# A change to a kernel

A Trainium2 kernel in raw Bass. Each change is traced through the code before it is run; then its result is given, and at the end why.

## The inputs

The reference program's inputs, by name, type and shape:

~~~text
L0_attn_x: float32 [4, 1024, 512]
L0_attn_Wq_down: float32 [512, 192]
L0_attn_q_norm_w: float32 [192]
L0_attn_Wq_up: float32 [192, 2048]
L0_attn_Wq_pe: float32 [192, 1024]
L0_attn_Wkv_down: float32 [512, 128]
L0_attn_kv_norm_w: float32 [128]
L0_attn_Wkv_up: float32 [128, 2048]
L0_attn_Wk_pe: float32 [512, 64]
L0_attn_k_pe_norm_w: float32 [64]
L0_attn_Wo: float32 [2048, 512]
L0_ffn_weight: float32 [512, 512]
L0_ffn_rram_variation: float32 [512, 512]
~~~

## The kernel

This version passes the check below. Parts that the changes do not touch are left out, as marked.

~~~python
from contextlib import ExitStack
import numpy as np
import concourse.bass as bass
from concourse import mybir
F32 = mybir.dt.float32
F32R = mybir.dt.float32r
BF16 = mybir.dt.bfloat16
ALU = mybir.AluOpType
ACT = mybir.ActivationFunctionType
AX_X = mybir.AxisListType.X
NB = 4
NT = 8
NG = 4
# ... lines 14 to 20 stand in the diff
class Line:
    def __init__(self, ctx, nc, name):
        self.sem = ctx.enter_context(nc.semaphore(name))
        self.value = 0
class Task:
    def __init__(self, engine, waits, issue, line, step, after, busy, lag, key):
        self.engine, self.issue, self.line, self.step = engine, issue, line, step
        self.waits = [w for w in waits if w is not None]
        self.after = [w for w in after if w is not None]
        self.busy, self.lag, self.key = busy, lag, key
        self.token = None
class Queues:
    ENGINES = ("tensor", "vector", "scalar", "gpsimd", "sync")
    HOP = {"tensor": 197, "vector": 130, "scalar": 150, "gpsimd": 165, "sync": 100}
    TO_TENSOR = 60
    def __init__(self):
        self.tasks = []
        self.key = 0
    def put(self, engine, waits, issue, line=None, step=1, after=(), busy=100, lag=0, key=None):
        t = Task(engine, waits, issue, line, step, after, busy, lag,
                 (self.key if key is None else key, len(self.tasks)))
        self.tasks.append(t)
        return t
    def order(self):
        left, users = {}, {}
        for t in self.tasks:
            needs = set(t.waits) | set(t.after)
            left[t] = len(needs)
            for w in needs:
                users.setdefault(w, []).append(t)
        open_ = {e: [t for t in self.tasks if t.engine == e and not left[t]] for e in self.ENGINES}
        free = {e: 0.0 for e in self.ENGINES}
        when = {t: 0.0 for t in self.tasks}
        out = {e: [] for e in self.ENGINES}
        for _ in self.tasks:
            at, e = min((max(free[e], min(when[t] for t in open_[e])), e) for e in self.ENGINES if open_[e])
            t = min((t for t in open_[e] if when[t] <= at), key=lambda t: t.key)
            open_[e].remove(t)
            free[e] = at + t.busy
            out[e].append(t)
            if t.line is not None:
                t.line.value += t.step
                t.token = (t.line.sem, t.line.value)
            for u in users.get(t, ()):
                same = t.engine == u.engine and t not in u.waits
                when[u] = max(when[u], free[e] + (0 if same else t.lag + self.HOP[e] + (self.TO_TENSOR if u.engine == "tensor" else 0)))
# ... lines 67 to 70 left out
    def play(self, tasks, eng):
        met = {}
        for t in tasks:
            for w in t.waits:
                sem, value = w.token
                if met.get(id(sem), 0) < value:
                    eng.wait_ge(sem, value)
# ... lines 78 to 81 left out
            if t.line is not None:
                last.then_inc(t.line.sem, t.step)
# ... lines 84 to 101 left out
def dve(n):
    return 69 + 1.04 * n
def dve2(n):
    return 130 + 0.52 * n
def act(n, extra=0):
    return 52 + 0.832 * n + extra
def mm(*cols):
    return sum(n / 2.4 for n in cols)
class Memory:
    def __init__(self, ctx, nc):
# ... lines 112 to 127 left out
        self.rope = own("rope", [128, NT, 2, 64])
        self.WB = own("WB", [128, 2, WBLOB], F32R)
        self.H = own("H", [128, 4, NT * 128], F32R)
        self.L = own("L", [128, 4, NT * 128], F32R)
        self.V = own("V", [128, NT, 256], F32R)
# ... lines 133 to 136 left out
        self.R1 = own("R1", [128, 2, 4, 64])
        self.R2 = own("R2", [128, 2, 4, 64])
        self.QS = own("QS", [128, 2, 4, 2, 64], F32R)
# ... lines 140 to 145 left out
        ctx.enter_context(nc.sbuf_tensor("map", [128, (at - start) // 4], F32))
        self.banks = [ctx.enter_context(nc.psum_tensor(f"bank{i}", [128, 1024], F32)) for i in range(4)]
    def over(self, name, base, at, shape, dt=F32):
        return self.nc.alloc_sbuf_tensor_at(name, shape, dt, offset=self.place[base] + 4 * at)
def token_parts(t, H, L, V, h_v, v_v):
    c = slice(t % NT * 128, (t % NT + 1) * 128)
    out = []
    for a in range(2):
        out.append((H[:, a:4:2, c].bitcast(F32), h_v[t, :, 0:2, a, :]))
        out.append((L[:, a:4:2, c].bitcast(F32), h_v[t, :, 2:4, a, :]))
    out.append((V[:, t % NT, :].bitcast(F32), v_v[t, :, 1024:1280]))
    return out
def prepare(nc, ctx, q, A, sh, hscr, oscr, wscr):
    def sb(name, shape, dt=F32):
        return ctx.enter_context(nc.sbuf_tensor(name, shape, dt))
    def line(name):
        return Line(ctx, nc, "p_" + name)
    put = q.put
    over = sh.over
    wdh = over("wdh", "P", 0, [128, 4, 384], F32R)
    wdl = over("wdl", "P", 1536, [128, 4, 384], F32R)
    wfh = over("wfh", "P", 3072, [128, 4, 512], F32R)
    wfl = over("wfl", "P", 5120, [128, 4, 512], F32R)
    tmp = over("tmp", "P", 7168, [128, 768], F32R)
    pa = over("pa", "P", 7936, [128, 256])
    XH = over("XH", "QH", 0, [128, 2, 512], F32R)
    XL = over("XL", "QH", 1024, [128, 2, 512], F32R)
    XQ = over("XQ", "QL", 0, [128, 2, 512], F32R)
    XN = over("XN", "QL", 1024, [128, 2, 512])
    X = over("X", "QP", 0, [128, 8, 512])
    XG = over("XG", "PH", 0, [128, 2, 512], BF16)
    kv = over("kv", "PH", 512, [128, 2, 256])
    pbw = over("pbw", "PL", 0, [128, 256])
    KR = over("KR", "PL", 256, [128, 3, 3, 64])
    junk = over("junk", "PL", 832, [128, 192])
    CR = over("CR", "ACC", 0, [128, 8, 384])
    OP = over("OP", "ACC", 3072, [128, 2, 512])
    HT = over("HT", "YH", 0, [128, 3, 1280], F32R)
    fw = over("fw", "H", 0, [128, 4, 512])
    fr = over("fr", "H", 2048, [128, 4, 512])
# ... lines 186 to 191 stand in the diff
    tq = over("tq", "L", 3072, [128, 1024])
    ident, rope, H, L, V, WB = sh.ident, sh.rope, sh.H, sh.L, sh.V, sh.WB
    maskf = sb("maskf", [128, 128])
    nw = sb("nw", [128, 384])
    eps = sb("eps", [128, 2])
# ... lines 197 to 202 stand in the diff
    pX, pD, (pF, pC), pW = ([b[:, 0:512], b[:, 512:1024]] for b in sh.banks)
    l_sq = line("sq")
    ld_i = line("ld_i")
    ld_c = line("ld_c")
    ld_f = line("ld_f")
    ld_d = line("ld_d")
    ld_w = line("ld_w")
    ld_wo = line("ld_wo")
    st_w = [line("st_w0"), line("st_w1")]
    ld_x = [line(f"ld_x{i}") for i in range(8)]
    st_h = [line(f"st_h{i}") for i in range(3)]
    st_o = [line(f"st_o{i}") for i in range(2)]
    l_eps, l_nw, l_wdh, l_wdl, l_fw0, l_fw1, l_fw2, l_fw = (line(n) for n in (
        "eps", "nw", "wdh", "wdl", "fw0", "fw1", "fw2", "fw"))
    l_st, l_xn, l_xt, l_xh, l_xl, l_xq = (line(n) for n in ("st", "xn", "xt", "xh", "xl", "xq"))
    l_d, l_f, l_cr, l_o, l_ss, l_cn, l_kp, l_ct, l_hh, l_hl, l_vv = (
        line(n) for n in ("d", "f", "cr", "o", "ss", "cn", "kp", "ct", "hh", "hl", "vv"))
    l_k = line("k")
    l_wt, l_we, l_wc, l_wm, l_wh, l_wl = (line(n) for n in ("wt", "we", "wc", "wm", "wh", "wl"))
    x_tok = {}
    def dma(waits, dst, src, ln, after=()):
        return put("sync", waits, lambda e: e.dma_start(dst, src), ln, 16, after=after,
                   busy=60 + dst.size() / 90, lag=2000)
    def load_x(t, waits):
        x_tok[t] = dma(waits, X[:, t % 8, :], A["x"][t // NT, (t % NT) * 128:(t % NT + 1) * 128, :],
                       ld_x[t % 8])
    q.key = -10
    id_ld = put("scalar", [], lambda e: e.dma_start(ident[:, :], A["ident"]), ld_i, 16, busy=60, lag=2500)
    for t in range(4):
        load_x(t, [])
    d_ld = None
    for lo, n, w in ((0, 192, "Wq_down"), (192, 128, "Wkv_down"), (320, 64, "Wk_pe")):
        d_ld = dma([], wd[:, :, lo:lo + n], A[w].rearrange("(c p) n -> p c n", p=128), ld_d, [d_ld])
    c_ld = None
    for dst, src in (
# ... lines 238 to 240 left out
        (rope[:, :, :, :], A["rope"].rearrange("(n p) a d -> p n a d", p=128)),
        (maskf[:, :], A["mask"]),
    ):
        c_ld = put("scalar", [], lambda e, d=dst, s=src: e.dma_start(d, s), ld_c, 16, after=[c_ld], busy=60,
                   lag=9000)
    f_ld = None
    for dst, w in ((fw, "weight"), (fr, "rram")):
        f_ld = dma([], dst[:, :, :], A[w].rearrange("(c p) n -> p c n", p=128), ld_f, [f_ld])
    for t in range(4, 8):
        load_x(t, [])
    put("gpsimd", [], lambda e: e.memset(eps[:, 0:1], LN_EPS), l_eps)
    for dst, src in ((sh.identb, ident), (sh.identr, ident), (sh.maskb, maskf)):
        consts = put("gpsimd", [id_ld, c_ld], lambda e, d=dst, s=src: e.tensor_copy(d[:, :], s[:, :]), l_k, busy=500)
    eps_t = put("gpsimd", [], lambda e: e.memset(eps[:, 1:2], RMS_EPS), l_eps)
    put("scalar", [eps_t], lambda e: e.activation(junk[:, 0:1], eps[:, 0:1], ACT.Sqrt), l_sq, busy=1500, key=-20)
    nwq = put("vector", [c_ld], lambda e: e.tensor_scalar(nw[:, 0:192], nw[:, 0:192], SCALE, None, ALU.mult),
              l_nw)
    wd_hi = put("scalar", [d_ld], lambda e: e.activation(wdh[:, :, :], wd[:, :, :], ACT.Copy), l_wdh,
                busy=act(1536))
    wd_lo = put("vector", [wd_hi], lambda e: e.tensor_tensor(wdl[:, :, :], wd[:, :, :], wdh[:, :, :],
                                                             ALU.subtract), l_wdl, busy=dve(1536))
    q.key = 0.5
    ternary = []
    for c in range(4):
        g = ternary[c - 2] if c >= 2 else None
        a = put("vector", [f_ld, g], lambda e, c=c: e.tensor_scalar(
            FT[:, c % 2, :], fw[:, c, :], -0.2, -0.6, ALU.is_lt, ALU.mult), l_fw, busy=dve2(512))
        b = put("vector", [f_ld], lambda e, c=c: e.tensor_scalar(
            fw[:, c, :], fw[:, c, :], 0.2, 0.6, ALU.is_gt, ALU.mult), l_fw, busy=dve2(512), after=[a])
        b = put("vector", [a, b], lambda e, c=c: e.tensor_tensor(
            fw[:, c, :], fw[:, c, :], FT[:, c % 2, :], ALU.add), l_fw, busy=dve(512))
        ternary.append(put("vector", [b], lambda e, c=c: e.tensor_tensor(
            fr[:, c, :], fr[:, c, :], fw[:, c, :], ALU.add), l_fw, busy=dve(512)))
    w_free = [None, None]
    w_turn = 0
    for c in range(4):
        bank = pW[w_turn % 2]
        def tr(e, c=c, bank=bank):
            for o in range(4):
                m = e.transpose(bank[:, o * 128:(o + 1) * 128], fr[:, o, c * 128:(c + 1) * 128], ident[:, :])
            return m
        t = put("tensor", ternary + [id_ld, w_free[w_turn % 2]], tr, l_fw1, busy=440)
        h = put("scalar", [t], lambda e, c=c, bank=bank: e.activation(
            wfh[:, c, :], bank[:, :], ACT.Copy, scale=-0.5), l_fw2, busy=act(512))
        f_done = w_free[w_turn % 2] = put("vector", [h], lambda e, c=c, bank=bank: e.scalar_tensor_tensor(
            out=wfl[:, c, :], in0=bank[:, :], scalar=-0.5, in1=wfh[:, c, :], op0=ALU.mult,
            op1=ALU.subtract), l_fw, busy=dve(560))
        w_turn += 1
    T = NB * NT
# ... lines 290 to 301 stand in the diff
        a = put("vector", [y], lambda e: e.tensor_tensor(s[:, 3, :], s[:, 2, :], s[:, 2, :], ALU.mult), l_st,
                busy=busy)
        a = put("vector", [a, v], lambda e: e.tensor_tensor(s[:, 3, :], s[:, 3, :], s[:, 1, :], ALU.mult), l_st,
                busy=busy)
        a = put("vector", [a], lambda e: e.tensor_scalar(s[:, 3, :], s[:, 3, :], -0.5, 1.5, ALU.mult, ALU.add),
                l_st, busy=busy)
        return put("vector", [a], lambda e: e.tensor_tensor(s[:, 4, :], s[:, 2, :], s[:, 3, :], ALU.mult), l_st,
                   busy=busy)
    def stats(quad):
        m = quad % 2
        for k in range(4):
            t = 4 * quad + k
            a = put("vector", [x_tok[t], bn.get(t - 4)], lambda e, t=t, k=k: e.bn_stats(
                ST[:, k, :], X[:, t % 8, :]), l_st, busy=600)
# ... lines 316 to 327 stand in the diff
            for c in range(4):
                m = e.transpose(bank[:, c * 128:(c + 1) * 128], XN[:, t % 2, c * 128:(c + 1) * 128], ident[:, :])
            return m
        xt[t] = put("tensor", [xn[t], id_ld, xq.get(t - 2), xl.get(t - 2)], tr, l_xt, busy=440)
        xh[t] = put("scalar", [xt[t], dmm.get(t - 2)], lambda e: e.activation(
            XH[:, t % 2, :], bank[:, :], ACT.Copy), l_xh, busy=act(512))
        g = put("vector", [xh[t]], lambda e: e.tensor_scalar(
            XG[:, t % 2, :], bank[:, :], 0.33, None, ALU.is_gt), l_xq, busy=dve(512))
        xq[t] = put("vector", [g, xh[t], fmm.get(t - 2)], lambda e: e.scalar_tensor_tensor(
            out=XQ[:, t % 2, :], in0=bank[:, :], scalar=-0.33, in1=XG[:, t % 2, :], op0=ALU.is_lt,
            op1=ALU.subtract), l_xq, busy=dve(512))
        xl[t] = put("vector", [xh[t], dmm.get(t - 2)], lambda e: e.tensor_tensor(
            XL[:, t % 2, :], bank[:, :], XH[:, t % 2, :], ALU.subtract), l_xl, busy=dve(512))
    def project(t):
# ... lines 342 to 344 left out
                xhc, xlc = XH[:, t % 2, c * 128:(c + 1) * 128], XL[:, t % 2, c * 128:(c + 1) * 128]
                e.matmul(bd[:, 0:384], xhc, wdh[:, c, :], start=(c == 0), stop=False)
                e.matmul(bd[:, 0:384], xhc, wdl[:, c, :], start=False, stop=False)
                m = e.matmul(bd[:, 0:384], xlc, wdh[:, c, :], start=False, stop=(c == 3))
            return m
        def ffn(e):
            for c in range(4):
                xc = XQ[:, t % 2, c * 128:(c + 1) * 128]
                e.matmul(pF[:, :], xc, wfh[:, c, :], start=(c == 0), stop=False)
                m = e.matmul(pF[:, :], xc, wfl[:, c, :], start=False, stop=(c == 3))
            return m
        dmm[t] = put("tensor", [xl[t], wd_lo, cr.get(t - 2)], down, l_d, busy=mm(*[384] * 12))
# ... lines 357 to 384 stand in the diff
            (C[:, sl, 128:256], 192, 320, r[1], [vv.get(t - 3)]),
            (KR[:, sl, 0, :], 320, 384, r[2], [kp.get(t - 3)]),
        ):
            a = put("vector", free + more, lambda e, dst=dst, lo=lo, hi=hi, rr=rr: e.scalar_tensor_tensor(
# ... lines 389 to 397 stand in the diff
            (KR[:, sl, 2, 32:64], KR[:, sl, 0, 0:32], rope[:, i, 1, 32:64]),
        ):
            p = put("gpsimd", [a, c_ld, kp.get(t - 3)], lambda e, dst=dst, s0=s0, s1=s1: e.tensor_tensor(
                dst, s0, s1, ALU.mult), l_kp, busy=250, after=[p])
        b = p
        for o in (384, 448):
# ... lines 404 to 420 stand in the diff
            HT[:, sl, 512:1024], pC[:, :], HT[:, sl, 0:512], ALU.subtract), l_hl, busy=dve(512))
# ... lines 422 to 428 stand in the diff
        ldd = wst["ld"]
        for dst, src, w in ((kv[:, :, :], kv_v[:, :, c2], "t"), (ua[:, :], A["Wq_up"][0:128, c4], "t"),
                            (ub[0:64, :], A["Wq_up"][128:192, c4], "t"),
                            (ub[64:128, :], A["Wq_up"][128:192, c4], "t"),
                            (pa[:, :], A["Wq_pe"][0:128, c2], "q"), (pbw[0:64, :], A["Wq_pe"][128:192, c2], "q"),
                            (pbw[64:128, :], A["Wq_pe"][128:192, c2], "q")):
            ldd = dma(wst[w], dst, src, ld_w, [ldd])
        wst["ld"] = ldd
        wo_ld = dma([wst["w"]], wo[:, :, :], wo_v[:, 4 * g:4 * g + 4, :], ld_wo)
        store = stores.get(g + 2)
        blob = WB[:, g % 2, :]
        def bank():
            k = wst["turn"] % 2
            wst["turn"] += 1
            return pW[k], w_free[k], k
        def tr(srcs):
            pk, free, k = bank()
            def go(e):
                for j, src in enumerate(srcs):
                    m = e.transpose(pk[:, j * 128:(j + 1) * 128], src, ident[:, :])
                return m
            wst["p"] = put("tensor", [ldd, id_ld, free], go, l_wt, busy=440, after=[wst["p"]])
            return pk, wst["p"], k
        pk, t0, k = tr([ua[:, h * 128:(h + 1) * 128] for h in range(4)])
        e0 = w_free[k] = put("scalar", [t0, wst["m"]], lambda e, pk=pk: e.activation(
            tq[:, 0:512], pk[:, :], ACT.Copy), l_we, busy=act(512))
        pk, t1, k = tr([ub[:, h * 128:(h + 1) * 128] for h in range(4)])
        e1 = w_free[k] = put("scalar", [t1, wst["m"]], lambda e, pk=pk: e.activation(
            tq[:, 512:1024], pk[:, :], ACT.Copy), l_we, busy=act(512))
        pk, t2, k = tr([kv[:, a, h * 128:(h + 1) * 128] for a in range(2) for h in range(2)])
        e2 = w_free[k] = put("scalar", [t2, wst["m"], wst["w"]], lambda e, pk=pk: e.activation(
            tk[:, :], pk[:, :], ACT.Copy), l_we, busy=act(512))
        wst["t"] = [t2]
        def products(off):
            pk, free, k = bank()
            def go(e):
                for h in range(4):
                    m = e.matmul(pk[:, h * 128:(h + 1) * 128], tq[:, off + h * 128:off + (h + 1) * 128],
                                 tk[:, (h // 2) * 128:(h // 2 + 1) * 128], start=True, stop=True)
                return m
            wst["p"] = put("tensor", [e0, e1, e2, free], go, l_wm, busy=880, after=[wst["p"]])
            return pk, wst["p"], k
        def two_parts(pk, tok, k, hi, lo):
            a = put("scalar", [tok, store], lambda e: e.activation(hi, pk[:, :], ACT.Copy), l_wh,
                    busy=act(512))
# ... lines 474 to 479 stand in the diff
            b = put("scalar", [tok, free], lambda e: e.activation(
                tmp[64:128, off:off + n], src[64:128, :], ACT.Copy), l_wh, busy=act(n))
            c = put("vector", [a, b, store], lambda e: e.tensor_tensor(
                blob[64:128, at:at + n], src[64:128, :], tmp[64:128, off:off + n], ALU.subtract), l_wl,
                busy=dve(n))
            return [a, b, c]
        done = []
        pk, t3, k = products(0)
        done += two_parts(pk, t3, k, blob[:, WMA:WMA + 512], blob[:, WMA + 512:WMA + 1024])
        pk, t4, k = products(512)
        x = stacked(pk, 512, WMB, 0, t4, wst.get("tmp"))
        w_free[k] = x[-1]
        done += x
        wst["m"] = t4
        a = put("scalar", [ldd, store], lambda e: e.activation(blob[:, WQA:WQA + 256], pa[:, :], ACT.Copy), l_wh,
                busy=act(256))
        b = put("vector", [a, store], lambda e: e.tensor_tensor(
            blob[:, WQA + 256:WQA + 512], pa[:, :], blob[:, WQA:WQA + 256], ALU.subtract), l_wl, busy=dve(256))
        x = stacked(pbw, 256, WQB, 512, ldd, wst.get("tmp"))
        done += [a, b] + x
        wst["tmp"] = x[-1]
        wst["q"] = [b, x[-1]]
        for h in range(4):
            pk, free, k = bank()
            w = put("tensor", [e2, wo_ld, free], lambda e, h=h, pk=pk: e.matmul(
# ... lines 505 to 511 stand in the diff
        wst["end"] = done + [w, wst["t"][0]]
    for quad in range(T // 4 + 1):
        if quad < T // 4:
            q.key = 4 * quad
            stats(quad)
            for t in range(4 * quad, 4 * quad + 4):
                q.key = t
                norm(t)
                turn(t)
                project(t)
# ... lines 522 to 544 stand in the diff
        "h": hstore, "o": ostore, "w": wst["store"],
    }
def attend(nc, ctx, q, sh, prep, hscr, oscr, wscr, out):
# ... lines 548 to 556 stand in the diff
    ACC, P, PH, PL, YH, YL = sh.ACC, sh.P, sh.PH, sh.PL, sh.YH, sh.YL
# ... lines 558 to 563 stand in the diff
        "ld_q", "ld_k", "ld_v", "ld_o", "st"))
    l_s, l_mx, l_ex, l_rc, l_sc, l_t, l_ph, l_pl, l_pv, l_yh, l_yl, l_c, l_acc = (line(n) for n in (
        "s", "mx", "ex", "rc", "sc", "t", "ph", "pl", "pv", "yh", "yl", "c", "acc"))
    l_m, l_qh, l_ql, l_r, l_rp, l_qs, l_qq, l_qp = (line(n) for n in (
        "m", "qh", "ql", "r", "rp", "qs", "qq", "qp"))
    N = NB * NG * NT
    def where(n):
        return n // (NG * NT), n // NT % NG, n % NT
    wo = {}
    wb, lq, lk, lv, lo_, st_tok = {}, {}, {}, {}, {}, {}
    ex_tok, sc_tok, slots, slot_last, p_free = {}, {}, {}, {}, {}
    t_tok, pts, pt_lo, pt_pv = {}, {}, {}, {}
    y_lo, c_tok, acc_tok, a_last = {}, {}, {}, {}
    qdone, qpart, q_used, rope_done, qs_tok, tr_last = {}, {}, {}, {}, {}, {}
    state = {"m": None, "S": 0, "P": 0, "pt": 0, "pe_m": None}
    s_free = [None, None]
    def dma(waits, dst, src, ln, after=()):
        return put("sync", waits, lambda e: e.dma_start(dst, src), ln, 16, after=after,
                   busy=60 + dst.size() / 90, lag=2000)
    def load_w(gi, waits):
        wb[gi] = dma(waits + [prep["w"][gi % NG]], WB[:, gi % 2, 0:WO].bitcast(F32), wscr[gi % NG, :, 0:WO], ld_w[gi % 2])
    def load_wo(gi, waits):
        wo[gi] = dma(waits + [prep["w"][gi % NG]], WB[:, gi % 2, WO:].bitcast(F32), wscr[gi % NG, :, WO:], ld_wo[gi % 2])
    h_v = hscr.rearrange("t p (z a n) -> t p z a n", a=2, n=128)
    def load_h(t, waits, a, lines):
        parts = token_parts(t, H, L, V, h_v, hscr)
        waits = waits + [prep["h"][t]]
        first = dma(waits, *parts[2 * a], lines[t % NT])
        return dma(waits, *parts[2 * a + 1], lines[t % NT], [first])
    def load_q(t, waits):
        lq[t] = load_h(t, waits, 0, ld_q)
    def load_k(t, waits):
        lk[t] = load_h(t, waits, 1, ld_k)
    def load_v(t, waits):
        lv[t] = dma(waits + [prep["h"][t]], *token_parts(t, H, L, V, h_v, hscr)[4], ld_v[t % NT])
    def load_o(t, waits):
        lo_[t] = dma(waits + [prep["o"][t]], ACC[:, t % NT, :], oscr[t, :, :], ld_o[t % NT])
    def score(n, h):
# ... lines 602 to 608 left out
        S = pS[slot]
# ... lines 610 to 615 left out
        tok = None
        for lo, hi in cuts:
# ... lines 618 to 628 left out
            waits = [lk[b * NT + t] for t in range(wide // 128)] + [s_free[slot]]
            waits += list(qdone[n // 2][h // 2]) + [qpart[n // 2][i % 2]]
            tok = put("tensor", waits, mul, l_s, busy=mm(*[hi - lo] * 5, 128 if diag else 0), after=[tok, a_last.get(n)])
        a_last[n] = tok
        before = slot_last.get(ps)
# ... lines 634 to 645 left out
    def turn(n, j):
# ... lines 647 to 650 left out
        def tr(e):
# ... lines 652 to 655 left out
        t = put("tensor", [sc_tok[(n, h)] for h in range(4)] + [pt_lo.get(k - 2)], tr, l_t, busy=428,
                after=[t_tok.get(k - 1)])
# ... lines 658 to 660 left out
        hi = put("scalar", [t, pt_pv.get(k - 2)], lambda e: e.activation(
# ... lines 662 to 664 left out
    def weigh(n, j):
# ... lines 666 to 673 left out
        pt_pv[k] = put("tensor", [pt_lo[k], lv[b * NT + j]] + y_free, mul, l_pv, busy=640,
                       after=[pt_pv.get(k - 1)])
        if j == i:
            hi = put("scalar", [pt_pv[k], c_tok.get(n - 2)], lambda e: e.activation(
# ... lines 678 to 680 left out
    def combine(n):
# ... lines 682 to 684 left out
        tok = None
        for h in range(4):
# ... lines 687 to 693 left out
            tok = put("tensor", [y_lo[n], state["m"], wo[n // NT]], mul, l_c, busy=640,
                      after=[tok, state["pe_m"]])
# ... lines 696 to 705 left out
    def up(pr, half):
# ... lines 707 to 710 left out
        tok = None
        for k in range(2):
            def mul(e, k=k):
# ... lines 714 to 718 left out
                e.matmul(o, mh, H[:, QA, c], start=True, stop=False)
                e.matmul(o, mh, L[:, QA, c], start=False, stop=False)
                e.matmul(o, ml, H[:, QA, c], start=False, stop=False)
                e.matmul(o, mb, H[:, QB, c], start=False, stop=False)
                return e.matmul(o, mb, L[:, QB, c], start=False, stop=True)
            tok = put("tensor", [wb[pr // 4], lq[t], lq[t + 1], state["m"]], mul, l_m, busy=545,
                      after=[tok, state["pe_m"]])
        state["pe_m"] = tok
        src = pM[:, :].rearrange("p (h n) -> p h n", h=2)
        b2, h2 = pr % 2, slice(2 * half, 2 * half + 2)
        free = a_last.get(2 * pr - 3)
        hi = put("scalar", [tok, free], lambda e: e.activation(QH[:, b2, h2, :], src, ACT.Copy), l_qh,
                 busy=act(512))
        lo = put("vector", [hi, free], lambda e: e.tensor_tensor(
            QL[:, b2, h2, :], src, QH[:, b2, h2, :], ALU.subtract), l_ql, busy=dve(512))
        state["m"] = lo
        qdone.setdefault(pr, {})[half] = (hi, lo)
        q_used[pr] = tok
    def up_pe(pr):
        b, g, i = where(2 * pr)
        W = WB[:, (pr // 4) % 2, :]
        t = b * NT + i
        tok = None
        for k in range(2):
            def mul(e, k=k):
                c = slice((i + k) * 128, (i + k + 1) * 128)
                o = pM[:, k * 256:(k + 1) * 256]
                wh, wl, ws = W[:, WQA:WQA + 256], W[:, WQA + 256:WQA + 512], W[:, WQB:WQB + 256]
                e.matmul(o, H[:, QA, c], wh, start=True, stop=False)
                e.matmul(o, H[:, QA, c], wl, start=False, stop=False)
                e.matmul(o, L[:, QA, c], wh, start=False, stop=False)
                e.matmul(o, H[:, QB, c], ws, start=False, stop=False)
                return e.matmul(o, L[:, QB, c], ws, start=False, stop=True)
            tok = put("tensor", [wb[pr // 4], lq[t], lq[t + 1], state["m"]], mul, l_m, busy=545,
                      after=[tok, state["pe_m"]])
        state["pe_m"] = tok
        src = pM[:, :].rearrange("p (t h d) -> p t h d", t=2, h=4)
        def tab(a, lo, hi):
            return rope[:, i:i + 2, a, lo:hi].unsqueeze(2).to_broadcast([128, 2, 4, hi - lo])
        prev = rope_done.get(pr - 1)
        a = put("vector", [tok, prev], lambda e: e.tensor_tensor(
            R1[:, :, :, :], src, tab(0, 0, 64), ALU.mult), l_r, busy=dve(512))
        a = put("vector", [tok, prev], lambda e: e.tensor_tensor(
            R2[:, :, :, 0:32], src[:, :, :, 32:64], tab(1, 0, 32), ALU.mult), l_r, busy=dve(256), after=[a])
# ... lines 763 to 774 stand in the diff
                m = e.transpose(pM[:, h * 128:(h + 1) * 128].bitcast(F32R),
                                QS[:, k, h, :, :].rearrange("p a d -> p (a d)"), identr[:, :])
            return m
        tok = put("tensor", [qs_tok[pr], state["m"]], tr, l_qq, busy=240, after=[state["pe_m"]])
        tr_last[pr] = state["pe_m"] = tok
        ev = put("scalar", [tok, a_last.get(2 * pr - 3)], lambda e: e.activation(
            QP[:, pr % 2, :, k * 128:(k + 1) * 128], pM[:, :].rearrange("p (h n) -> p h n", h=4), ACT.Copy),
            l_qp, busy=act(512))
        state["m"] = ev
        qpart.setdefault(pr, {})[k] = ev
    late = prep["late"]
    q.key = BASE - 7
    for t in range(NT):
        lq[t] = lk[t] = lv[t] = None
        load_o(t, late)
    for gi in range(2):
        wb[gi] = wo[gi] = None
    for n in range(-3, N + 1):
        b, g, i = where(n)
        q.key = BASE + n + 0.1
        if n % 2 and 0 <= n + 3 < N:
            up_pe((n + 3) // 2)
        if 0 <= n - 1 < N:
            q.key = BASE + n + 0.2
            combine(n - 1)
        if n % 2 and 0 <= n + 3 < N:
            q.key = BASE + n + 0.3
            up((n + 3) // 2, 0)
            q.key = BASE + n + 0.6
            up((n + 3) // 2, 1)
        if n % 2 == 0 and 0 <= n + 2 < N:
            q.key = BASE + n + 0.3
            turn_pe((n + 2) // 2, 0)
            turn_pe((n + 2) // 2, 1)
        if 0 <= n + 1 < N:
            for h in range(4):
                q.key = BASE + n + 0.05 + 0.2 * h
                score(n + 1, h)
        if 0 <= n < N:
            for j in range(i + 1):
                q.key = BASE + n + 0.9 * j / (i + 1)
                turn(n, j)
                q.key = BASE + n + 0.9 * (j + 1) / (i + 1) - 0.5
                weigh(n, j)
            q.key = BASE + n + 0.9
# ... lines 820 to 833 left out
    q.key = 1e6
# ... lines 835 to 838 left out
def build(nc, A, out):
    hscr = nc.dram_tensor("hscr", [NB * NT, 128, 1280], F32).ap()
    oscr = nc.dram_tensor("oscr", [NB * NT, 128, 512], F32).ap()
    wscr = nc.dram_tensor("wscr", [NG, 128, WBLOB], F32).ap()
    with ExitStack() as ctx:
        sh = Memory(ctx, nc)
        q = Queues()
        prep = prepare(nc, ctx, q, A, sh, hscr, oscr, wscr)
# ... lines 847 to 852 left out
def constants():
# ... lines 854 to 856 left out
    rope = np.stack([np.concatenate([cos, cos], 1), np.concatenate([-sin, sin], 1)], 1).astype(np.float32)
# ... lines 858 to 875 left out
~~~

## The check

Each version is built for the chip and then run in the instruction-level simulator with its race detector on. The run must end, and the outputs must be finite and agree with the reference within bounds. A version can fail by a data race, a semaphore race, a deadlock, NaN or inf, wrong values, a read of memory that it has not written, or a refusal by the build. The simulator fills memory that was never written with NaN and refuses most reads of bytes that still belong to an earlier tile. The race detector takes semaphore waits and drains, with what follows from them, as order. Queue order serves between TensorE's matmuls and transposes, except in the row-tile case below; on another engine it does not order a compute instruction's write after an earlier compute instruction's read, whatever the distance. It also counts as data races, when nothing orders them, two engines on one PSUM bank and 32-partition quadrant, reads included; two matmuls from different row tiles of one tiling mode into one bank and quadrant; and two Pool instructions in which different Q7 cores both read or both write the same 16 partitions, the cores being counted from each operand's start partition. A wait on an engine's compute instruction covers its earlier compute instructions. Most reads of SBUF or PSUM bytes last written under another tensor's name are refused, padding included.

## Change 1, to the kernel above

~~~diff
--- before.py
+++ after.py
@@ -14,7 +14,9 @@
 QA, KA, QB, KB = range(4)
 WMA, WMB, WQA, WQB, WO = 0, 1024, 1536, 2048, 2304
 WBLOB = 6400
-BASE = 100
+BASE = 38
+NLAST = 4
+POOLH = ()
 SCALE = float(192) ** -0.5
 LN_EPS = 1e-5
 RMS_EPS = 1e-6
@@ -186,6 +188,7 @@
     FT = over("FT", "V", 0, [128, 2, 512])
     wo = over("wo", "V", 0, [128, 4, 512])
     wd = over("wd", "L", 0, [128, 4, 384])
+    WC = over("WC", "L", 0, [128, 2, 512])
     ua = over("ua", "L", 1536, [128, 512])
     ub = over("ub", "L", 2048, [128, 512])
     tk = over("tk", "L", 2560, [128, 512])
@@ -197,6 +200,7 @@
     ST = sb("ST", [128, 4, 6])
     MV = sb("MV", [128, 2, 4, 2])
     SM = sb("SM", [128, 2, 5, 4])
+    NM = sb("NM", [128, 2, 4])
     SS = sb("SS", [128, 2, 12])
     RM = sb("RM", [128, 2, 5, 12])
     C = sb("C", [128, 3, 512])
@@ -290,12 +294,19 @@
     rstd, xn, xq, xt, xh, xl, dmm, fmm, cr, od = ({} for _ in range(10))
     cn, kp, ct, hh, hl, vv, rms, ostore, hstore, sqd = ({} for _ in range(10))
     normed = {}
-    bn, oe = {}, {}
+    bn, oe, cb = {}, {}, {}
+    l_od, l_wlp = line("od"), line("wlp")
+    l_kbs, l_vhs, l_vvd = line("kbs"), line("vhs"), line("vvd")
     l_oe = line("oe")
-    ld_h = line("ld_h")
-    def newton(s, var, eps_c, add, busy, first, free, n):
+    ld_h, ld_l = line("ld_h"), line("ld_l")
+    h_v = hscr.rearrange("t p (z a n) -> t p z a n", a=2, n=128)
+    def tile_parts(t):
+        return token_parts(t, H, L, V, h_v, hscr)
+    roots = []
+    def newton(s, var, eps_c, add, busy, first, free):
         r = put("scalar", [first, eps_t, free], lambda e: e.activation(
             s[:, 0, :], var, ACT.Sqrt, bias=eps_c), l_sq, busy=200)
+        roots.append(r)
         v = put("vector", [first, free], lambda e: e.tensor_scalar(s[:, 1, :], var, add, None, ALU.add), l_st,
                 busy=busy)
         y = put("vector", [r], lambda e: e.reciprocal(s[:, 2, :], s[:, 0, :]), l_st, busy=busy)
@@ -316,12 +327,15 @@
             bn[t] = put("vector", [a, xn.get(t - 8)], lambda e, k=k: e.bn_aggr(MV[:, m, k, :], ST[:, k, :]),
                         l_st, busy=80)
         rstd[quad] = newton(SM[:, m, :, :], MV[:, m, :, 1], eps[:, 0:1], LN_EPS, 75, bn[4 * quad + 3],
-                            xn.get(4 * quad - 5), 4)
+                            xn.get(4 * quad - 5))
+        rstd[quad] = put("vector", [rstd[quad]], lambda e: e.scalar_tensor_tensor(
+            out=NM[:, m, :], in0=MV[:, m, :, 0], scalar=-1.0, in1=SM[:, m, 4, :], op0=ALU.mult, op1=ALU.mult),
+            l_st, busy=75)
     def norm(t):
         m, k = (t // 4) % 2, t % 4
-        xn[t] = put("vector", [rstd[t // 4], xt.get(t - 2)], lambda e: e.tensor_scalar(
-            XN[:, t % 2, :], X[:, t % 8, :], MV[:, m, k, 0:1], SM[:, m, 4, k:k + 1], ALU.subtract, ALU.mult),
-            l_xn, busy=dve2(512), after=[xn.get(t - 1)])
+        xn[t] = put("scalar", [rstd[t // 4], xt.get(t - 2)], lambda e: e.activation(
+            XN[:, t % 2, :], X[:, t % 8, :], ACT.Identity, bias=NM[:, m, k:k + 1], scale=SM[:, m, 4, k:k + 1]),
+            l_xn, busy=act(512, 235), after=[xn.get(t - 1)])
     def turn(t):
         bank = pX[t % 2]
         def tr(e):
@@ -357,28 +371,35 @@
         fmm[t] = put("tensor", [xq[t], f_done, oe.get(t - 1)], ffn, l_f, busy=mm(*[512] * 8))
         cr[t] = put("scalar", [dmm[t], normed.get(t - 8)], lambda e: e.activation(
             CR[:, t % 8, :], bd[:, 0:384], ACT.Copy), l_cr, busy=act(384))
-        oe[t] = put("scalar", [fmm[t], ostore.get(t - 2)], lambda e: e.activation(
+        if t >= T - NLAST:
+            oe[t] = od[t] = put("vector", [fmm[t], bn[t], xn[t]], lambda e: e.tensor_tensor(
+                X[:, t % 8, :], pF[:, :], X[:, t % 8, :], ALU.add), l_od, busy=dve(512))
+            ostore[t] = dma([od[t]], oscr[t, :, :], X[:, t % 8, :], st_o[t % 2])
+            return
+        oe[t] = put("scalar", [fmm[t], od.get(t - 2)], lambda e: e.activation(
             OP[:, t % 2, :], pF[:, :], ACT.Copy), l_oe, busy=act(512))
-        od[t] = put("gpsimd", [oe[t]], lambda e: e.tensor_tensor(
-            OP[:, t % 2, :], OP[:, t % 2, :], X[:, t % 8, :], ALU.add), l_o, busy=1225)
-        ostore[t] = dma([od[t]], oscr[t, :, :], OP[:, t % 2, :], st_o[t % 2])
+        od[t] = put("gpsimd", [oe[t], bn[t], xn[t]], lambda e: e.tensor_tensor(
+            X[:, t % 8, :], OP[:, t % 2, :], X[:, t % 8, :], ALU.add), l_o, busy=1225)
+        ostore[t] = dma([od[t]], oscr[t, :, :], X[:, t % 8, :], st_o[t % 2])
         if t + 8 < T:
-            load_x(t + 8, [od[t], bn[t], xn[t]])
+            load_x(t + 8, [ostore[t]])
     def squares(t):
         k, m = t % 4, (t // 4) % 2
         for j, (lo, hi) in enumerate(((0, 192), (192, 320), (320, 384))):
-            sqd[t] = put("scalar", [cr[t], rms.get(t // 4 - 2), sqd.get(t, sqd.get(t - 1))],
+            sqd[t] = put("scalar", [cr[t], rms.get(t - 8), sqd.get(t, sqd.get(t - 1))],
                          lambda e, j=j, lo=lo, hi=hi: e.activation(
                 junk[:, 0:hi - lo], CR[:, t % 8, lo:hi], ACT.Square, scale=float(hi - lo) ** -0.5,
                 accum_out=SS[:, m, 3 * k + j:3 * k + j + 1]), l_ss, busy=act(hi - lo, 180))
-    def rms_quad(quad):
-        m = quad % 2
-        rms[quad] = newton(RM[:, m, :, :], SS[:, m, :], eps[:, 1:2], RMS_EPS, 80, sqd[4 * quad + 3],
-                           normed.get(4 * quad - 5), 12)
+    def rms_part(quad, k0, k1):
+        m, c = quad % 2, slice(3 * k0, 3 * k1)
+        tok = newton(RM[:, m, :, c], SS[:, m, c], eps[:, 1:2], RMS_EPS, 80, sqd[4 * quad + k1 - 1],
+                     normed.get(4 * quad - 5))
+        for k in range(k0, k1):
+            rms[4 * quad + k] = tok
     def compress(t):
         m, k, i, sl = (t // 4) % 2, t % 4, t % NT, t % 3
         r = [RM[:, m, 4, 3 * k + j:3 * k + j + 1] for j in range(3)]
-        free = [rms[t // 4], nwq, ct.get(t - 3)]
+        free = [rms[t], nwq, ct.get(t - 3)]
         a = cn.get(t - 1)
         for dst, lo, hi, rr, more in (
             (C[:, sl, 0:128], 0, 128, r[0], []), (C[:, sl, 256:320], 128, 192, r[0], []),
@@ -389,9 +410,14 @@
                 out=dst, in0=CR[:, t % 8, lo:hi], scalar=rr, in1=nw[:, lo:hi], op0=ALU.mult, op1=ALU.mult),
                 l_cn, busy=dve(hi - lo), after=[a])
         cn[t] = normed[t] = a
-        kb = put("gpsimd", [a, ct.get(t - 3)], lambda e: e.tensor_copy(C[:, sl, 320:384], C[:, sl, 256:320]),
-                 l_kp, busy=350)
-        p = kb
+        if t >= T - NLAST:
+            kb = put("scalar", [a, ct.get(t - 3)], lambda e: e.activation(
+                C[:, sl, 320:384], C[:, sl, 256:320], ACT.Copy), l_kbs, busy=150)
+            p = None
+        else:
+            p = kb = put("gpsimd", [a, ct.get(t - 3)], lambda e: e.tensor_copy(
+                C[:, sl, 320:384], C[:, sl, 256:320]), l_kp, busy=350)
+        cb[t] = kb
         for dst, s0, s1 in (
             (KR[:, sl, 1, :], KR[:, sl, 0, :], rope[:, i, 0, :]),
             (KR[:, sl, 2, 0:32], KR[:, sl, 0, 32:64], rope[:, i, 1, 0:32]),
@@ -404,17 +430,22 @@
             b = put("gpsimd", [p, ct.get(t - 3)], lambda e, o=o: e.tensor_tensor(
                 C[:, sl, o:o + 64], KR[:, sl, 1, :], KR[:, sl, 2, :], ALU.add), l_kp, busy=280, after=[b])
         kp[t] = b
-        vh = put("gpsimd", [a, hstore.get(t - 3)], lambda e: e.tensor_copy(
-            HT[:, sl, 1024:1152], C[:, sl, 128:256]), l_vv, busy=550)
-        vv[t] = put("gpsimd", [vh], lambda e: e.tensor_tensor(
-            HT[:, sl, 1152:1280], C[:, sl, 128:256], HT[:, sl, 1024:1152], ALU.subtract), l_vv, busy=430)
+        if t >= T - NLAST:
+            vh = put("scalar", [a, hstore.get(t - 3)], lambda e: e.activation(
+                HT[:, sl, 1024:1152], C[:, sl, 128:256], ACT.Copy), l_vhs, busy=200)
+        else:
+            vh = put("gpsimd", [a, hstore.get(t - 3)], lambda e: e.tensor_copy(
+                HT[:, sl, 1024:1152], C[:, sl, 128:256]), l_vv, busy=550)
+        vv[t] = put("vector" if t >= T - NLAST else "gpsimd", [vh, hstore.get(t - 3)], lambda e: e.tensor_tensor(
+            HT[:, sl, 1152:1280], C[:, sl, 128:256], HT[:, sl, 1024:1152], ALU.subtract),
+            l_vvd if t >= T - NLAST else l_vv, busy=dve(128) if t >= T - NLAST else 430)
     def turn_c(t):
         sl = t % 3
         def tr(e):
             for c in range(4):
                 m = e.transpose(pC[:, c * 128:(c + 1) * 128], C[:, sl, c * 128:(c + 1) * 128], ident[:, :])
             return m
-        ct[t] = put("tensor", [cn[t], kp[t], hl.get(t - 1), id_ld], tr, l_ct, busy=440)
+        ct[t] = put("tensor", [cn[t], kp[t], cb[t], hl.get(t - 1), id_ld], tr, l_ct, busy=440)
         hh[t] = put("scalar", [ct[t], hstore.get(t - 3)], lambda e: e.activation(
             HT[:, sl, 0:512], pC[:, :], ACT.Copy), l_hh, busy=act(512))
         hl[t] = put("vector", [hh[t]], lambda e: e.tensor_tensor(
@@ -422,7 +453,7 @@
         hstore[t] = dma([hl[t], vv[t]], hscr[t, :, :], HT[:, sl, :].bitcast(F32), st_h[sl])
     wo_v = A["Wo"].rearrange("(h v) n -> v h n", v=128)
     kv_v = A["Wkv_up"].rearrange("p (a n) -> p a n", a=2)
-    wst = {"t": [], "m": None, "w": ternary[-1], "q": [], "p": None, "store": {}, "ld": None, "turn": w_turn}
+    wst = {"t": [], "m": None, "w": ternary[-1], "q": [], "p": None, "store": {}, "copy": 0, "cp": [wd_lo, wd_lo], "ld": None, "turn": w_turn}
     def weights(g):
         stores = wst["store"]
         c4, c2 = slice(512 * g, 512 * g + 512), slice(256 * g, 256 * g + 256)
@@ -474,6 +505,16 @@
             w_free[k] = put("vector", [a, store], lambda e: e.tensor_tensor(lo, pk[:, :], hi, ALU.subtract),
                             l_wl, busy=dve(512))
             return [a, w_free[k]]
+        def two_parts_pool(pk, tok, k, hi, lo):
+            s = wst["copy"] % 2
+            wst["copy"] += 1
+            a = put("scalar", [tok, wst["cp"][s]], lambda e: e.activation(WC[:, s, :], pk[:, :], ACT.Copy), l_wh,
+                    busy=act(512))
+            b = w_free[k] = put("scalar", [tok, store], lambda e: e.activation(hi, pk[:, :], ACT.Copy), l_wh,
+                                busy=act(512))
+            c = wst["cp"][s] = put("gpsimd", [a, b, store], lambda e: e.tensor_tensor(lo, WC[:, s, :], hi, ALU.subtract),
+                                   l_wlp, busy=1225)
+            return [a, b, c]
         def stacked(src, n, at, off, tok, free):
             a = put("scalar", [tok, store], lambda e: e.activation(
                 blob[0:64, at:at + n], src[0:64, :], ACT.Copy), l_wh, busy=act(n))
@@ -505,7 +546,7 @@
                 pk[:, :], tk[:, 256 + (h // 2) * 128:384 + (h // 2) * 128], wo[:, h, :], start=True, stop=True),
                 l_wm, busy=860, after=[wst["p"]])
             wst["p"] = w
-            done += two_parts(pk, w, k, blob[:, WO + 512 * h:WO + 512 * h + 512],
+            done += (two_parts_pool if h % 2 in POOLH else two_parts)(pk, w, k, blob[:, WO + 512 * h:WO + 512 * h + 512],
                               blob[:, WO + 2048 + 512 * h:WO + 2560 + 512 * h])
         wst["w"] = w
         stores[g] = dma(done, wscr[g, :, :], blob.bitcast(F32), st_w[g % 2])
@@ -522,23 +563,32 @@
                 squares(t)
         if 1 <= quad:
             q.key = 4 * quad
-            rms_quad(quad - 1)
+            for k0, k1 in ((0, 4),) if quad < T // 4 else ((0, 2), (2, 4)):
+                rms_part(quad - 1, k0, k1)
             for t in range(4 * quad - 4, 4 * quad):
-                q.key = t + 4.5
+                q.key = t + 5.5
                 compress(t)
                 turn_c(t)
+        if quad == 3:
+            q.key = 20
+            early_h = None
+            for t in range(NT):
+                for j in (0, 2):
+                    early_h = dma([hstore[t], f_done], *tile_parts(t)[j], ld_h, [early_h])
         if 1 <= quad <= NG:
             q.key = 4 * quad + 6
             weights(NG - quad)
         if quad == NG:
-            q.key = 4 * quad + 7
-            first = None
-            h_v = hscr.rearrange("t p (z a n) -> t p z a n", a=2, n=128)
+            q.key = 28
+            early_l = None
             for t in range(NT):
-                for dst, src in token_parts(t, H, L, V, h_v, hscr):
-                    first = dma([hstore[t], wd_hi, wd_lo, f_done] + wst["end"], dst, src, ld_h, [first])
+                for j in (1, 3, 4):
+                    early_l = dma([hstore[t], wd_hi, wd_lo] + wst["end"], *tile_parts(t)[j], ld_l, [early_l])
     return {
-        "early": [dmm[T - 1], fmm[T - 1], xt[T - 1], xq[T - 1], xl[T - 1], cr[T - 1], oe[T - 1], od[T - 1], sqd[T - 1], first,
+        "banks": [dmm[T - 1], fmm[T - 1], xq[T - 1], xl[T - 1], cr[T - 1], oe[T - 1], early_h, early_l, consts] + w_free
+        + wst["end"],
+        "roots": roots,
+        "early": [dmm[T - 1], fmm[T - 1], xt[T - 1], xq[T - 1], xl[T - 1], cr[T - 1], oe[T - 1], od[T - 1], sqd[T - 1], early_h, early_l,
                   consts] + w_free + wst["end"],
         "late": [normed[T - 1], kp[T - 1], vv[T - 1], hl[T - 1], hstore[T - 3], hstore[T - 2], hstore[T - 1], ostore[T - 2],
                  ostore[T - 1]],
@@ -548,9 +598,9 @@
     def line(name):
         return Line(ctx, nc, "a_" + name)
     early = prep["early"]
-    gate = {e: q.put(e, early, None, busy=0, key=q.key) for e in q.ENGINES}
-    def put(engine, waits, issue, line=None, step=1, after=(), busy=100, lag=0):
-        return q.put(engine, waits, issue, line, step, list(after) + [gate[engine]], busy, lag)
+    gate = {e: q.put(e, prep["banks"] if e == "tensor" else early, None, busy=0, key=(BASE - 10)) for e in q.ENGINES}
+    def put(engine, waits, issue, line=None, step=1, after=(), busy=100, lag=0, key=None):
+        return q.put(engine, waits, issue, line, step, list(after) + [gate[engine]], busy, lag, key)
     nm, sm, rc = (ctx.enter_context(nc.sbuf_tensor(n, [128, 8], F32)) for n in ("nm", "sm", "rc"))
     ident, identr, identb, maskb, rope = sh.ident, sh.identr, sh.identb, sh.maskb, sh.rope
     WB, H, L, V = sh.WB, sh.H, sh.L, sh.V
@@ -558,6 +608,9 @@
     QH, QL, QP, QS, R1, R2 = sh.QH, sh.QL, sh.QP, sh.QS, sh.R1, sh.R2
     pS, pT = sh.banks[0:2], [sh.banks[3][:, 0:512], sh.banks[2][:, 0:512]]
     pY, pM = sh.banks[2][:, 512:1024], sh.banks[3][:, 512:1024]
+    l_rv, l_tab = line("rv"), line("tab")
+    put("scalar", prep["roots"], lambda e: e.activation(sm[:, 0:1], rope[:, 0, 0, 0:1], ACT.Exp), l_tab, busy=1400,
+        key=BASE - 9)
     ld_w = [line("ld_w0"), line("ld_w1")]
     ld_wo = [line("ld_wo0"), line("ld_wo1")]
     ld_q, ld_k, ld_v, ld_o, st = ([line(f"{n}{i}") for i in range(NT)] for n in (
@@ -763,12 +816,13 @@
         a = put("vector", [tok, prev], lambda e: e.tensor_tensor(
             R2[:, :, :, 32:64], src[:, :, :, 0:32], tab(1, 32, 64), ALU.mult), l_r, busy=dve(256), after=[a])
         state["m"] = a
-        r = put("gpsimd", [a], lambda e: e.tensor_tensor(
-            R1[:, :, :, :], R1[:, :, :, :], R2[:, :, :, :], ALU.add), l_rp, busy=1225)
+        eng, ln, busy = ("gpsimd", l_rp, 1225) if pr else ("vector", l_rv, dve(512))
+        r = put(eng, [a], lambda e: e.tensor_tensor(
+            R1[:, :, :, :], R1[:, :, :, :], R2[:, :, :, :], ALU.add), ln, busy=busy)
         hi = put("scalar", [r, tr_last.get(pr - 1)], lambda e: e.activation(
             QS[:, :, :, 0, :], R1[:, :, :, :], ACT.Copy), l_qs, busy=act(512, 40))
-        rope_done[pr] = qs_tok[pr] = put("gpsimd", [hi, tr_last.get(pr - 1)], lambda e: e.tensor_tensor(
-            QS[:, :, :, 1, :], R1[:, :, :, :], QS[:, :, :, 0, :], ALU.subtract), l_rp, busy=1225)
+        rope_done[pr] = qs_tok[pr] = put(eng, [hi, tr_last.get(pr - 1)], lambda e: e.tensor_tensor(
+            QS[:, :, :, 1, :], R1[:, :, :, :], QS[:, :, :, 0, :], ALU.subtract), ln, busy=busy)
     def turn_pe(pr, k):
         def tr(e):
             for h in range(4):
~~~

### Trace

**Step 1. Hunks in order.**
- Constants: `BASE` goes from 100 to 38; `NLAST = 4`; `POOLH = ()`.
- New names: `WC` over L, `NM` in SBUF.
- New lines: `od`, `wlp`, `kbs`, `vhs`, `vvd`, `ld_l`. `newton` loses `n` and records `roots`.
- `stats`/`norm`: `NM` = -mean*rstd; XN is now made by ScalarE Identity with bias and scale.
- `project`: the sum now goes into X in place, and `ostore` reads X instead of OP. The last four tiles add on VectorE from pF. `oe` waits `od[t-2]`; `load_x(t+8)` waits `ostore[t]`.
- `squares`, `rms_part`: RMS is keyed per tile, and the last quad is split in halves.
- `compress`/`turn_c`: the last four tiles move `kb`, `vh` and `vv` off Pool; `cb[t]` is added to the waits.
- `weights`: `two_parts_pool` is chosen only by `POOLH`.
- Main loop: early loads of H (`early_h`) and of L and V (`early_l`).
- Return value: `banks`, `roots`, and an `early` with the new load tokens; `late` is unchanged.
- `attend`: the TensorE gate waits `banks`, the others `early`; an Exp warm-up is added; `up_pe` for pr=0 runs its rope sum on VectorE.

**Step 2. Is NM written before XN reads it?** `rstd[quad]` is rebound to the `scalar_tensor_tensor` that writes `NM[:, m, :]`. It waits on the last newton step, which wrote `SM[:, m, 4, :]`, and `xn[t]` waits on `rstd[t // 4]`. The result x*rstd - mean*rstd equals the old one. For reuse, quad 2 writes half 0 after newton's `free = xn.get(4*quad-5)` = xn[3]. That is now a ScalarE token, and it covers xn[0..2] since `after=[xn.get(t-1)]` keeps queue order. ScalarE takes `[P,1]` bias and scale operands, so the instruction is legal.

**Step 3. Does the in-place sum harm X?** `od[t]` waits `bn[t]` and `xn[t]`, so both readers of X[:, t%8] are finished. t=0 runs on Pool: OP slot 0 plus X slot 0 into X slot 0. `oe[2]` waits `od[0]`, which frees OP slot 0. `load_x(8, [ostore[0]])` waits for the store's completion before rewriting slot 0. At t=28, VectorE reads pF, and `fmm[29]` waits `oe[28]`, which is the same task. Pool never touches PSUM here. These orders close within `prepare`.

**Step 4. Does `st_o` now have two stores in flight under one wait?** `oe[t]` no longer waits `ostore[t-2]`. Sync carries ostore[t], load_x(t+8) and ostore[t+2]. If load_x(t+8), waiting at 16*(t//2+1), is queued before ostore[t+2], the queue itself stops the second increment. Load_x becomes ready about 60+728+2100 = 2888 ns after ostore[t] in the model. Tile pace on TensorE is about 440+1920+1707+440 = 4.5 us, so two tiles span 9 us. Ordinarily load_x comes first. A bunching of Pool `od` tasks (2450 ns for two) could reverse it, so the semaphore race is possible but unlikely. For t = 24..31 there is no load_x, and `late` waits the final counts of 30 and 31, which need every increment.

**Step 5. RMS, compress, weights.** `rms_part(7,0,2)` and `(2,4)` slice columns 0:6 and 6:12 of RM and SS, and `free = [rms[t], ...]` picks the right half. `cb[t]` in `turn_c` supplies the ScalarE wait for C columns 320:384 at t=28..31, and `hstore` waits `vv`, whose chain includes `vh`. With `POOLH = ()`, `h % 2 in POOLH` is always false, so WC and `l_wlp` are never used. Semaphores: roughly 130 in all, of the 256 on the core, of which some are reserved.

**Step 6. Early loads.** `early_h` writes only H (parts 0 and 2), after `f_done`, which follows the transposes that read fr. `early_l` writes L and V after `wd_hi`, `wd_lo` and `wst["end"]`, so wd, ua, ub, tk, tq and wo are finished. Each chain is waited at its last count only, which needs all of its increments. That closes them.

**Step 7. The gate against the new reader of X.** `X = over("X", "QP", 0, [128, 8, 512])` lies on QP. Which attention instruction first writes QP? `turn_pe(0, 0)`: `ev` writes `QP[:, pr % 2, :, k*128:...]`, which is QP's first half and so part of X's low slots. Its waits are `[tok, a_last.get(-3)]`, the second being None, plus the ScalarE gate on `early`.

Who last reads X slots 0..3? Formerly it was the Pool `od`, before the gate token `od[T-1]`. Now it is `ostore[24]`..`ostore[27]`, by `dma([od[t]], oscr[t, :, :], X[:, t % 8, :], ...)`. `early` lists `od[T-1]`, `early_h` and `early_l`, but no `ostore`. `banks` holds none either. The stores stand only in `late`.

**Step 8. Does some other chain supply that order?** `tok` of `turn_pe` waits `qs_tok[0]` and `state["m"]`. `qs_tok[0]` is on VectorE, through `hi`, `r` and `a` back to `up_pe`'s matmul. That matmul waits wb[0], lq[0], lq[1] (all set to None) and `state["m"]` (None at first). No store appears. `load_x(t+8)` stops at t = 23, so nothing there waits on ostore[24]. `load_o(t, late)` waits all of them, but writes ACC on the sync queue, and nothing before `ev` depends on it.

Could completion of `early_l`, also a sync DMA, cover the store? The Trainium skill's DMA page says completion is not FIFO per issuing engine and that two DMAs through one engine are not ordered. A semaphore on later loads therefore does not order the store's read of X.

**Step 9. A second look at the same hole.** X is 4096 floats per partition. The printed order has R1 (512), R2 (512) and QS (1024) soon after the place where QP's line would fall, which would put slots 4..7 on them; the line that places QP is left out, so that part is not certain. If so, `up_pe(0)` writes R1 right after the gate, while ostore[28] has only just been issued behind `od[28]`, and that race is tight. The overlap with QP itself needs no hidden layout.

Also, `od[26]` and `od[27]` are on Pool, whereas `od[T-1]` is now on VectorE. A VectorE token covers Pool work only as far as VectorE had waited for it, and moving pr=0's sum to VectorE removes another Pool wait. ScalarE may learn of them through `hh[28]` if that is queued earlier.

**Step 10. Other attention reads.** The Exp warm-up reads rope, ready through `consts` in `early`, and writes sm. `y_free` and the guards for PL and YH lie in left-out lines and are not judged.

**Step 11. Weighing.** The only edge that could order the stores of X before the QP write is a wait on `ostore`, and both gates lack it on every schedule. The semaphore race of step 4 needs bunching; nothing found points to a deadlock or a refusal. Values may well come out right, since DMAs finish in microseconds, but the detector works from waits. The forecast is a data race between the `ostore` DMA reads of X and attention's first writes over QP (and probably R1, R2 and QS).

Verdict before the run: it fails with a data race (chance of passing: 17 in 100).

### Result

The version failed with a data race.

~~~text
RaceCondition: Single-core race (core 0)
WRITE(R1_62) without proper synchronization with prior op READ(X_81) that updates p_st_o0 to 240, but this WRITE only waited on p_st_o0 >= 224. The prior op is SDMA packets on HWDGE queue of SP (qSPDynamicHW) engines 0,1,2,3,4,5,6,7,8,9,10,11,12,13,14,15 (#164 on engine 0).
Prior Instruction I-440 :  SP DMACopy wait:S[p_od]>=1 out=[dt.float32@oscr_set+1835008:[[512, 128], [1, 512]]] in=[dt.float32@X_81_set+2048:[[4096, 128], [1, 512]]] queue=qSPDynamicHW mode=Copy oob_is_err=True cce_op=AluOpType.bypass single_packet=False ant_dge_precooked=True  update:S[p_st_o0]+=16
Current Instruction I-7532 : DVE TensorTensor wait:S[a_m]>=2 out=[dt.float32@R1_62_set:[[512, 128], [1, 512]]] in=[dt.float32@bank3_set+512:[[1024, 128], [1, 512]], dt.float32@rope_53_set:[[1024, 128], [128, 2], [0, 4], [1, 64]]] op=AluOpType.mult  update:S[a_r]++1
~~~

## Trying a fix

Steps 7 to 9 found this. `p_st_o0` 240 is the fifteenth even store, `ostore[28]`; `X_81_set+2048` is its slot 4, under `R1_62`. Both final counts, 256, from `ostore[T - 2]` and `ostore[T - 1]`, belong in `early`: one gate covers QP, R1, R2, QS and the Pool sums too.

~~~diff
--- before.py
+++ after.py
@@ -590,5 +590,5 @@
         "roots": roots,
         "early": [dmm[T - 1], fmm[T - 1], xt[T - 1], xq[T - 1], xl[T - 1], cr[T - 1], oe[T - 1], od[T - 1], sqd[T - 1], early_h, early_l,
-                  consts] + w_free + wst["end"],
+                  ostore[T - 2], ostore[T - 1], consts] + w_free + wst["end"],
         "late": [normed[T - 1], kp[T - 1], vv[T - 1], hl[T - 1], hstore[T - 3], hstore[T - 2], hstore[T - 1], ostore[T - 2],
                  ostore[T - 1]],
~~~

Each `st_o` line takes 16 stores, so a wait at 256 needs every even or odd store, and each store follows its `od`. TensorE writes no SBUF and can keep `banks`. No store depends on a gate, so no cycle arises, and no semaphore or space is added. The remaining risk is a second race hidden behind this one, in left-out guards for PL and YH, or the shared `st_o` counts of step 4. It weighs little. Chance of passing: 84 in 100.

The patched version passed the check.

The run confirms that `ostore[T - 2]` and `ostore[T - 1]` in `early` remove the reported race; the patched version was not run on a chip. The patch cures the fault with more order than the first writes need: the gates of all four engines that take `early` now wait for every store. For sync this adds little, since its first printed loads, `load_o(t, late)`, waited for the same stores already. Waits on the first writers in `up_pe(0)` and `turn_pe(0, k)` are another place.

## Why change 1 failed

In the passing kernel X's last reader there was the Pool `od`, and `od[T - 1]` on that engine stood in `early`. The stores read OP, over ACC, and `late` guarded that.

The Trainium skill's DMA page gives the order to build on: wait on the DMA's completion semaphore before its bytes are reused. A wait on the producer of a store says nothing of the store's read. A chip has the same missing order and could store overwritten sums; the gate's wait on the last tiles makes a late store unlikely in practice (not run).

The trace in hindsight. Step 7 decided it: no `ostore` in either gate. The reported pair is not its pair, QP, but the R1 write that step 9 guessed from a left-out layout line. The message credits the R1 write with `p_st_o0 >= 224`, which is `ostore[26]` and the even stores before it, so it does not show that the QP write raced with a store.

Step 8 is false where it says that a semaphore on later loads does not order the store's read, and so is step 11 where it says that only a wait on `ostore` could order it. Within one ring, a later packet's write comes after an earlier packet's read. The completion of a load queued behind a store on the same rings therefore covers that store's read. No wait for 224 is printed; a load of `early_l` queued behind `ostore[26]` but ahead of `ostore[28]` would give that count (inferred).

Step 9 is false in "ostore[28] has only just been issued": the store waits only od[28], while the gate also waits fmm[31], three FFNs of about 1707 ns later, against a modelled store of 2888 ns.

Step 4 left a semaphore race possible. The queue order is fixed when the kernel is built, and the check of the patched version reported no such race. Step 10 left unseen guards open. Step 7's "The stores stand only in `late`" overlooks the returned `"o": ostore`, which in the printed code only `load_o` waits on; the gap it found is the same.

To carry over. When a DMA's source is moved to a buffer that a later phase overlays, check that the first writer of every overlapping name is ordered after the store's read, and not merely after its producer. A wait on the store's completion gives that order, directly or through other waits; so does the completion of a later DMA whose writes follow that read on every ring that the store used.
